# A change to a kernel

A Trainium2 kernel in raw Bass. Each change is traced through the code before it is run; then its result is given, and at the end why.

## The inputs

The reference program's inputs, by name, type and shape:

~~~text
L0_attn_x: float32 [4, 512, 128]
L0_attn_w_qkv: float32 [384, 128]
L0_attn_w_out: float32 [128, 128]
L0_attn_b_out: float32 [128]
L0_ffn_ln1_w: float32 [4, 128]
L0_ffn_ln2_w: float32 [4, 128]
L0_ffn_wq: float32 [4, 128, 1024]
L0_ffn_wk: float32 [4, 128, 256]
L0_ffn_wv: float32 [4, 128, 256]
L0_ffn_wo: float32 [4, 1024, 128]
L0_ffn_wr: float32 [4, 128, 8]
L0_ffn_wg: float32 [4, 8, 128, 256]
L0_ffn_wu: float32 [4, 8, 128, 256]
L0_ffn_wd: float32 [4, 8, 256, 128]
L1_attn_ln1_w: float32 [2, 128]
L1_attn_ln1_b: float32 [2, 128]
L1_attn_ln2_w: float32 [2, 128]
L1_attn_ln2_b: float32 [2, 128]
L1_attn_WQ: float32 [2, 8, 128, 16]
L1_attn_WK: float32 [2, 8, 128, 16]
L1_attn_WV: float32 [2, 8, 128, 16]
L1_attn_gn_w: float32 [2, 128]
L1_attn_gn_b: float32 [2, 128]
L1_attn_WG: float32 [2, 128, 128]
L1_attn_WO: float32 [2, 128, 128]
L1_attn_ffn_w1: float32 [2, 128, 512]
L1_attn_ffn_b1: float32 [2, 512]
L1_attn_ffn_w2: float32 [2, 512, 128]
L1_attn_ffn_b2: float32 [2, 128]
L1_ffn_W_A: float32 [8, 64, 128]
L1_ffn_W_B: float32 [8, 256, 64]
L1_ffn_W_up: float32 [8, 256, 128]
L1_ffn_W_down: float32 [8, 128, 256]
L2_attn_Wq: float32 [1024, 128]
L2_attn_Wk: float32 [1024, 128]
L2_attn_Wv: float32 [1024, 128]
L2_attn_Wo: float32 [128, 1024]
L2_attn_q_gamma: float32 [64]
L2_attn_q_beta: float32 [64]
L2_attn_k_gamma: float32 [64]
L2_attn_k_beta: float32 [64]
L2_ffn_Wq: float32 [128, 128]
L2_ffn_Wk: float32 [128, 128]
L2_ffn_Wv: float32 [128, 128]
L2_ffn_Wo: float32 [128, 128]
L2_ffn_bo: float32 [128]
L2_ffn_Wr: float32 [128, 8]
L2_ffn_We1: float32 [8, 128, 512]
L2_ffn_be1: float32 [8, 512]
L2_ffn_We2: float32 [8, 512, 128]
L2_ffn_be2: float32 [8, 128]
L2_ffn_ln1_g: float32 [128]
L2_ffn_ln1_b: float32 [128]
L2_ffn_ln2_g: float32 [128]
L2_ffn_ln2_b: float32 [128]
L3_attn_w_qkv: float32 [384, 128]
L3_attn_w_o: float32 [128, 128]
L3_ffn_weights: float32 [128, 128]
L3_ffn_scale: float32 [128]
L3_ffn_bias: float32 [128]
~~~

## The kernel

This version passes the check below. Parts that the changes do not touch are left out, as marked.

~~~python
import numpy as np
import concourse.bass as bass
from concourse import mybir
from contextlib import ExitStack, contextmanager, nullcontext
F32 = mybir.dt.float32
BF16 = mybir.dt.bfloat16
ACT = mybir.ActivationFunctionType
ALU = mybir.AluOpType
AX = mybir.AxisListType
B, S, D = 4, 512, 128
T = B * S
CH = 512
NC = T // CH
P = 128
L0_LAYERS, L1_LAYERS = 4, 2
class Memory:
    pass
@contextmanager
def stage(nc, names):
    with ExitStack() as held:
        sems = {n: held.enter_context(nc.semaphore(n)) for n in names.split()}
        with nc.Block() as block:
            yield block, sems
        for sem in sems.values():
            nc.gpsimd.sem_clear(sem)
        nc.all_engine_barrier()
class Chain:
    def __init__(self, eng, sem, per_round=0, round_=0):
        self.eng, self.sem, self.n, self.base = eng, sem, 0, round_ * per_round
        self.per_round = per_round
    def add(self, ins):
        ins.then_inc(self.sem, 1)
        self.n += 1
        return self.n
    def wait(self, n=None):
        self.eng.wait_ge(self.sem, self.base + (self.n if n is None else n))
    def link(self, ins):
        self.add(ins)
        self.wait()
    def close(self):
        assert self.n == self.per_round, (self.n, self.per_round)
def load_columns(nc, pairs):
    with stage(nc, "loaded") as (block, s):
        @block.sync
        def _(sp):
            for out, src in pairs:
                sp.dma_start(out, src).then_inc(s["loaded"], 16)
            sp.wait_ge(s["loaded"], 16 * len(pairs))
def norm_stage(nc, m, src, dst, eps, rms=False, weight=None, bias=None, clip=None,
# ... lines 50 to 54 left out
    with stage(nc, "clipped mean_ready centred squared var_ready log_ready rstd_ready v_step") as (block, s):
        @block.tensor
        def _(pe):
            if not rms:
                for c in range(NC):
                    if pre:
                        pe.wait_ge(s["clipped"], c + 1)
                    nc.tensor.matmul(mean_bank(c), m.mean_w[:], col(src, c), start=True, stop=True)\
                        .then_inc(s["mean_ready"], 1)
            for c in range(NC):
                pe.wait_ge(s["squared"], c + 1)
                nc.tensor.matmul(var_bank(c), m.mean_w[:], col(sq, c), start=True, stop=True)\
                    .then_inc(s["var_ready"], 1)
        @block.scalar
        def _(act):
            nc.scalar.preload_act_table_set("natural_log_exp_and_others")
            for c in range(NC):
                if rms and clip:
# ... lines 73 to 113 left out
def linear_attention_stage(nc, m, a):
    H, HD = 16, 8
    NT = S // P
# ... lines 117 to 119 left out
    kv = m.tmp2[:].rearrange("p (t n) -> p t n", t=8)
    ke = m.tmp3[:, 0:CH].rearrange("p (t n) -> p t n", t=NT)
    kvm = m.tmp3[:, 512:640]
    ksm = m.tmp3[:, 640:768]
# ... lines 124 to 126 left out
    with stage(nc, "q_ps kv_ps q_min q_exp k_min k_exp q_done k_done v_step sums_ps sums_done "
                   "num_ps o_done y_ps y_done") as (block, s):
        @block.tensor
        def _(pe):
            for b in range(B):
# ... lines 132 to 135 left out
                if b:
                    pe.wait_ge(s["k_done"], b)
                for t in range(NT):
                    last = nc.tensor.matmul(m.psum[:, 1 + t // 2, (t % 2) * 256:(t % 2) * 256 + 256],
                                            x[:, t * P:(t + 1) * P], w[:, 128:384], start=True, stop=True)
                last.then_inc(s["kv_ps"], 1)
                pe.wait_ge(s["k_done"], b + 1)
                for t in range(NT):
                    nc.tensor.matmul(m.psum[:, 3, 0:128], kv[:, t, 0:128], kv[:, t, 128:256],
                                     start=t == 0, stop=t == NT - 1)
                for t in range(NT):
                    last = nc.tensor.matmul(m.psum[:, 4, 0:128], kv[:, t, 0:128], m.ones[:],
                                            start=t == 0, stop=t == NT - 1)
                last.then_inc(s["sums_ps"], 1)
                pe.wait_ge(s["sums_done"], b + 1)
# ... lines 151 to 156 left out
        def _(act):
            nc.scalar.preload_act_table_set("natural_log_exp_and_others")
            for b in range(B):
                act.wait_ge(s["q_min"], b + 1)
                nc.scalar.activation(qe, qe, ACT.Exp).then_inc(s["q_exp"], 1)
                act.wait_ge(s["k_min"], b + 1)
                nc.scalar.activation(ke, ke, ACT.Exp).then_inc(s["k_exp"], 1)
        @block.vector
        def _(dve):
            step = Chain(dve, s["v_step"])
            kps = m.psum[:, 1:3, :].rearrange("p g (t n) -> p (g t) n", t=2)
            for b in range(B):
# ... lines 169 to 173 left out
                nc.vector.tensor_scalar(ke, kps[:, :, 0:128], 0.0, None, ALU.min).then_inc(s["k_min"], 1)
                nc.vector.tensor_copy(kv[:, 0:NT, 128:256], kps[:, :, 128:256])
                dve.wait_ge(s["q_exp"], b + 1)
                nc.vector.scalar_tensor_tensor(q, m.psum[:, 0, :], 0.0, qe, ALU.max, ALU.add).then_inc(s["q_done"], 1)
                dve.wait_ge(s["k_exp"], b + 1)
                nc.vector.scalar_tensor_tensor(kv[:, 0:NT, 0:128], kps[:, :, 0:128], 0.0, ke, ALU.max, ALU.add)\
                    .then_inc(s["k_done"], 1)
                dve.wait_ge(s["sums_ps"], b + 1)
# ... lines 182 to 192 left out
class SoftmaxShape:
    def __init__(self, rows, stacks, causal, rope, q_scale, y_scale):
# ... lines 195 to 200 left out
        self.at = {}
        for name, width in (("k", P), ("kr", P * rope), ("q", P * stacks), ("qr", P * stacks * rope),
                            ("v", self.v_cols), ("wo", P * stacks)):
            self.at[name] = at
            at += width
        self.cols = at
GROUPS = 4
UNITS = 16
def softmax_attention_stage(nc, m, sh, weights, first_group):
    NT = S // P
    tiles = lambda u: (tile(u) + 1) if sh.causal else NT
    C = sh.side_by_side
    head = lambda u: u // (C * NT) * C + u % C
    tile = lambda u: u % (C * NT) // C
    stack = lambda u: head(u) // sh.per_stack
    rows = lambda u: slice(head(u) % sh.per_stack * sh.rows, (head(u) % sh.per_stack + 1) * sh.rows)
    per_stack_units = sh.per_stack * NT
    PROJ = sh.stacks + 2
    V_STEPS = (1 + sh.stacks) * (1 if sh.rope else 0)
    T_BANK, O_BANK, W_BANK = 3, 5, 6
    steps = GROUPS * B
    FREE = 8
    TL, VL = 3, 4
    PROJ_AT = [8, 10, 12, 14][-PROJ:]
    def col(slot, name, k=0, width=P):
        return m.w[:, slot, sh.at[name] + k * P:sh.at[name] + k * P + width]
    hb = lambda slot: m.hb[:, slot, :]
    kT = lambda slot: m.tmp1[:, slot * CH:(slot + 1) * CH]
    qT = lambda slot, k: m.tmp2[:, (2 * slot + k) * CH:(2 * slot + k + 1) * CH]
    v = lambda slot: m.tmp1[:, 1024 + slot * CH:1024 + slot * CH + NT * sh.v_cols].rearrange("p (t n) -> p t n", t=NT)
    ropes = lambda i: m.tmp3[:, i * CH:(i + 1) * CH]
    oT = lambda k: m.tmp4[:, k * CH:(k + 1) * CH]
# ... lines 233 to 237 left out
    neg_max, row_sum, row_inv = m.small[:, 0:16], m.small[:, 16:32], m.small[:, 32:48]
    with stage(nc, "loaded0 loaded1 proj_ps proj_done s_ready max_ready exp_done inv_ready p_ready t_ready "
                   "pt_by_act pt_by_dve pv_done o_done y_ready y_done v_step") as (block, s):
        loaded = (s["loaded0"], s["loaded1"])
        def unit_of(n, j):
            return (n, j) if j < UNITS else (n + 1, j - UNITS)
        def wait_pt(eng, n, u):
            eng.wait_ge((s["pt_by_act"], s["pt_by_dve"])[u % 2], n * (UNITS // 2) + u // 2 + 1 + FREE)
        @block.sync
        def _(sp):
            def load(g, b, slot):
                sp.dma_start(m.w[:, slot, 0:sh.cols], weights[bass.ds(first_group + g, 1)].rearrange("o p n -> p (o n)"))\
                    .then_inc(loaded[slot], 16)
                sp.dma_start(hb(slot), m.h[:, bass.ds(b * CH, CH)]).then_inc(loaded[slot], 16)
# ... lines 252 to 263 left out
        def _(pe):
            def project(n, r, slot, k):
# ... lines 266 to 271 left out
                if k == PROJ - 1:
                    for t in range(NT):
                        last = nc.tensor.matmul(m.psum[:, W_BANK, t * sh.v_cols:(t + 1) * sh.v_cols],
                                                hb(slot)[:, t * P:(t + 1) * P],
                                                col(slot, "v", width=sh.v_cols), start=True, stop=True)
                else:
                    a, b = ("k", 0) if k == 0 else ("q", k - 1)
# ... lines 279 to 283 left out
            def scores(n, u, slot):
                if u == 0:
                    pe.wait_ge(s["proj_done"], PROJ * n + PROJ)
                pe.wait_ge(s["exp_done"], UNITS * n + u - s_before(u) + 1 + FREE)
                out, w = scores_ps(u), tiles(u) * P
                last = nc.tensor.matmul(out, qT(slot, stack(u))[rows(u), tile(u) * P:(tile(u) + 1) * P],
                                        kT(slot)[rows(u), 0:w], start=True, stop=not sh.causal)
                if sh.causal:
                    last = nc.tensor.matmul(out[:, w - P:w], m.ident_bf[:], m.causal_bf[:], start=False, stop=True)
                last.then_inc(s["s_ready"], 1)
            def transposes(n, u):
                pe.wait_ge(s["p_ready"], UNITS * n + u + 1)
                pe.wait_ge((s["pt_by_act"], s["pt_by_dve"])[u % 2], n * (UNITS // 2) + u // 2 + FREE)
                for t in range(tiles(u)):
                    last = nc.tensor.transpose(m.psum[:, T_BANK + u % 2, t * P:(t + 1) * P],
                                               p(u)[:, t * P:(t + 1) * P], m.ident[:])
                last.then_inc(s["t_ready"], 1)
            def values(n, u, slot):
                if (u + 1) % C:
                    return
                units = range(u + 1 - C, u + 1)
                if units[0] % per_stack_units == 0:
                    pe.wait_ge(s["o_done"], sh.stacks * n + stack(u) + 1)
                for i in units[-2:]:
                    wait_pt(pe, n, i)
                for t in range(tiles(u)):
                    for i in units:
                        c = slice(0, sh.rows) if sh.rope else rows(i)
                        last = nc.tensor.matmul(m.psum[rows(i), O_BANK, tile(i) * P:(tile(i) + 1) * P],
                                                v(slot)[:, t, c], pT(i)[:, t * P:(t + 1) * P],
                                                start=t == 0, stop=t == tiles(i) - 1)
                last.then_inc(s["pv_done"], C)
# ... lines 316 to 337 left out
        def _(act):
            nc.scalar.preload_act_table_set("natural_log_exp_and_others")
            def exponential(n, u):
                act.wait_ge(s["max_ready"], UNITS * n + u + 1)
                act.wait_ge(s["t_ready"], UNITS * n + u - 3 + FREE)
                nc.scalar.activation(p(u), scores_ps(u), ACT.Exp,
                                     bias=neg_max[:, u:u + 1], accum_out=row_sum[:, u:u + 1])\
                    .then_inc(s["exp_done"], 1)
            def evacuate(n, u):
                act.wait_ge(s["t_ready"], UNITS * n + u + 1 + FREE)
                act.wait_ge(s["pv_done"], UNITS * n + u - 2 * C + 1 + FREE)
                nc.scalar.copy(pT(u), m.psum[:, T_BANK + u % 2, 0:tiles(u) * P]).then_inc(s["pt_by_act"], 1)
            act.sem_inc(s["exp_done"], FREE)
            act.sem_inc(s["pt_by_act"], FREE)
            for j in range(VL):
                exponential(0, j)
# ... lines 354 to 363 left out
        def _(pool):
            def normalise(n, u):
                pool.wait_ge(s["inv_ready"], UNITS * n + u + 1)
                nc.gpsimd.tensor_tensor(p(u), p(u), row_inv[:, u:u + 1].to_broadcast([P, tiles(u) * P]), ALU.mult)\
                    .then_inc(s["p_ready"], 1)
            for j in range(VL - 1):
                normalise(0, j)
            with pool.Fori(0, steps // 2) as r:
                for slot in range(2):
                    for j in range(VL - 1, UNITS + VL - 1):
                        normalise(*unit_of(2 * r + slot, j))
        @block.vector
        def _(dve):
            w0, w1 = m.psum[:, W_BANK, :], m.psum[:, W_BANK + 1, :]
            def projected(n, slot, k, chain):
                dve.wait_ge(s["proj_ps"], PROJ * n + k + 1)
                if k == PROJ - 1:
                    last = nc.vector.tensor_copy(v(slot), w0[:, 0:NT * sh.v_cols].rearrange("p (t n) -> p t n", t=NT))
                elif sh.rope:
                    out, tab = (kT(slot), 0) if k == 0 else (qT(slot, k - 1), 2)
# ... lines 384 to 391 left out
            def maximum(n, u):
                dve.wait_ge(s["s_ready"], UNITS * n + u + 1)
                nc.vector.tensor_reduce(neg_max[:, u:u + 1], scores_ps(u), AX.X, ALU.max, negate=True)\
                    .then_inc(s["max_ready"], 1)
            def inverse(n, u):
                dve.wait_ge(s["exp_done"], UNITS * n + u + 1 + FREE)
                nc.vector.reciprocal(row_inv[:, u:u + 1], row_sum[:, u:u + 1]).then_inc(s["inv_ready"], 1)
            def evacuate(n, u):
                dve.wait_ge(s["t_ready"], UNITS * n + u + 1 + FREE)
                dve.wait_ge(s["pv_done"], UNITS * n + u - 2 * C + 1 + FREE)
                nc.vector.tensor_copy(pT(u), m.psum[:, T_BANK + u % 2, 0:tiles(u) * P]).then_inc(s["pt_by_dve"], 1)
            def step(r, slot, b):
                n = 2 * r + slot
                chain = Chain(dve, s["v_step"], V_STEPS, n + 1)
                for j in range(VL, UNITS + VL):
# ... lines 407 to 413 left out
                    if (j - VL) % per_stack_units == 0 and j > VL or last:
                        u = UNITS - 1 if last else j - VL - 1
                        dve.wait_ge(s["pv_done"], UNITS * n + u + 1 + FREE)
                        if stack(u) == 0:
                            dve.wait_ge(s["y_ready"], n + 1)
                        nc.vector.tensor_copy(oT(stack(u)), m.psum[:, O_BANK, :]).then_inc(s["o_done"], 1)
                dve.wait_ge(s["y_ready"], n + 1 + 1)
                xb = m.x[:, bass.ds(b * CH, CH)]
                nc.vector.scalar_tensor_tensor(xb, w0, sh.y_scale, xb, ALU.mult, ALU.add).then_inc(s["y_done"], 1)
                dve.wait_ge(s["y_done"], n + 2)
                chain.close()
            for name, credit in (("o_done", 1), ("y_done", 1), ("y_ready", 1), ("t_ready", FREE), ("pv_done", FREE),
                                 ("pt_by_dve", FREE)):
                dve.sem_inc(s[name], credit)
            chain = Chain(dve, s["v_step"], V_STEPS)
# ... lines 429 to 440 left out
NE, NT_ALL = 8, T // P
# ... lines 442 to 453 left out
        def _(pe):
            for t in range(NT_ALL):
                out = m.psum[:, 0, t * NE:(t + 1) * NE]
                if kind == "norm":
                    out = m.psum[:, t % 4, :]
                    if t >= 4:
                        pe.wait_ge(s["squared"], t - 3)
                nc.tensor.matmul(out, m.h[:, t * P:(t + 1) * P], m.w[:, 0, 0:n_w], start=True, stop=True)\
                    .then_inc(s["logits"], 1)
            pe.wait_ge(s["comb"], 1)
            nc.tensor.transpose(m.psum[:, 4, 0:128], comb, m.ident[:]).then_inc(s["comb_t"], 1)
# ... lines 465 to 494 left out
            def best(src, largest, onehot):
                link(nc.vector.tensor_reduce(largest, src, AX.X, ALU.max))
                link(nc.vector.tensor_tensor(eq, src, over_e(largest), ALU.is_ge))
                link(nc.vector.tensor_tensor(cand, eq, iota, ALU.mult))
                link(nc.vector.tensor_reduce(first, cand, AX.X, ALU.min))
                link(nc.vector.tensor_tensor(onehot, cand, over_e(first), ALU.is_equal))
# ... lines 501 to 524 left out
        def _(sp):
            sp.wait_ge(s["comb_s"], 1)
            sp.dma_start(scratch.rearrange("e (t k) -> (e t) k", k=P), m.big[:, 896:1024]).then_inc(s["stored"], 16)
            sp.wait_ge(s["stored"], 16)
class ExpertShape:
    def __init__(self, kind):
        self.kind = kind
        self.tiles = {"gated": 2, "lowrank": 2, "gelu": 4, "ffn": 4}[kind]
        wide = self.tiles * P
        parts = {"gated": (("g", wide), ("u", wide), ("d", wide)),
                 "lowrank": (("a", 64), ("g", wide), ("u", wide), ("d", wide)),
                 "gelu": (("g", wide), ("d", wide), ("b1", 4), ("b2", 1))}[{"ffn": "gelu"}.get(kind, kind)]
        self.at, at = {}, 0
        for name, width in parts:
            self.at[name] = at
            at += width
        self.cols = at
def experts_stage(nc, m, sh, weights, first, scratch):
    FT, LAG = sh.tiles, 2
    U = NC * FT
    PAIRS = 2 if sh.kind == "lowrank" else 3
    gelu, low = sh.kind in ("gelu", "ffn"), sh.kind == "lowrank"
    single = sh.kind == "ffn"
    SLOTS = 1 if single else 2
    rounds = lambda eng: nullcontext(0) if single else eng.Fori(0, NE // 2)
    per_load = 16 if single else 32
    w = lambda slot, name, f=0, width=P: m.w[:, slot, sh.at[name] + f * P:sh.at[name] + f * P + width]
    h = lambda c: m.h[:, c * CH:(c + 1) * CH]
    g_bank = lambda k: m.psum[:, 2 * (k % PAIRS), :]
# ... lines 554 to 559 left out
    part = lambda c: m.tmp3[:, c % 2 * CH:(c % 2 + 1) * CH]
    with stage(nc, "loaded0 loaded1 low_ps low_done gu_ps act_done h_done y_mm y_done acc_done") as (block, s):
        loaded = (s["loaded0"], s["loaded1"])
        @block.sync
        def _(sp):
            def load(e, slot):
                sp.dma_start(m.w[:, slot, 0:sh.cols], weights[bass.ds(first + e, 1)].rearrange("o p n -> p (o n)"))\
                    .then_inc(loaded[slot], 16)
                if single:
                    return
                sp.dma_start(m.gates[:, slot, :], scratch[bass.ds(e, 1)].to_broadcast([P, T])).then_inc(loaded[slot], 16)
            for slot in range(SLOTS):
                load(slot, slot)
            if single:
                return
            with sp.Fori(0, NE // 2 - 1) as r:
                for slot in range(2):
                    sp.wait_ge(s["acc_done"], NC * (2 * r + slot + 1) + 1)
                    load(2 * r + 2 + slot, slot)
        @block.tensor
        def _(pe):
            with rounds(pe) as r:
                for slot in range(SLOTS):
                    e = 2 * r + slot
                    pe.wait_ge(loaded[slot], per_load * r + per_load)
                    def low_rank(c):
                        if c >= 2:
                            pe.wait_ge(s["low_done"], NC * e + c - 1)
                        nc.tensor.matmul(low_bank(c), w(slot, "a", width=64), h(c), start=True, stop=True)\
                            .then_inc(s["low_ps"], 1)
                    for k in range(U + LAG):
                        c, f = k // FT, k % FT
                        if k < U:
                            if low and f == 0:
                                if c == 0:
                                    low_rank(0)
                                if c + 1 < NC:
                                    low_rank(c + 1)
                                pe.wait_ge(s["low_done"], NC * e + c + 1)
                            if k >= PAIRS:
                                pe.wait_ge(s["h_done"], U * e + k - PAIRS + 1)
                            if low:
                                last = nc.tensor.matmul(g_bank(k), w(slot, "g", f)[0:64], low_sb(c), start=True, stop=True)
                            else:
                                last = nc.tensor.matmul(g_bank(k), w(slot, "g", f), h(c), start=True, stop=True)
                            if not gelu:
                                last = nc.tensor.matmul(u_bank(k), w(slot, "u", f), h(c), start=True, stop=True)
                            last.then_inc(s["gu_ps"], 1)
                        k -= LAG
                        if k >= 0:
                            c, f = k // FT, k % FT
                            if f == 0:
                                pe.wait_ge(s["y_done"], NC * e + max(c - 1, 0) + 1)
                            pe.wait_ge(s["h_done"], U * e + k + 1)
                            nc.tensor.matmul(y_bank(c), w(slot, "d", f), hidden(k), start=f == 0, stop=f == FT - 1)\
                                .then_inc(s["y_mm"], 1)
        @block.scalar
        def _(act):
            with rounds(act) as r:
                for slot in range(SLOTS):
                    e = 2 * r + slot
                    for k in range(U):
                        act.wait_ge(s["gu_ps"], U * e + k + 1)
                        if gelu:
                            if k >= 3:
                                act.wait_ge(s["y_mm"], U * e + k - 2)
                            nc.scalar.activation(hidden(k), g_bank(k), ACT.Silu if single else ACT.Gelu, bias=w(slot, "b1")[:, k % FT:k % FT + 1])\
                                .then_inc(s["h_done"], 1)
                        else:
                            if k >= 3:
                                act.wait_ge(s["h_done"], U * e + k - 2)
                            nc.scalar.activation(gate_act(k), g_bank(k), ACT.Silu).then_inc(s["act_done"], 1)
        @block.vector
        def _(dve):
            dve.sem_inc(s["y_done"], 1)
            dve.sem_inc(s["acc_done"], 1)
            with rounds(dve) as r:
                for slot in range(SLOTS):
                    e = 2 * r + slot
                    def low_copy(c):
                        dve.wait_ge(s["low_ps"], NC * e + c + 1)
                        if c >= 2:
                            dve.wait_ge(s["gu_ps"], U * e + (c - 1) * FT)
                        nc.vector.tensor_copy(low_sb(c), low_bank(c)).then_inc(s["low_done"], 1)
                    for k in range(U + LAG):
                        if low and k < U and k % FT == 0:
                            if k == 0:
                                low_copy(0)
                            elif k // FT >= 1:
                                low_copy(k // FT)
                        if k < U and not gelu:
                            dve.wait_ge(s["act_done"], U * e + k + 1)
                            if k >= 3:
                                dve.wait_ge(s["y_mm"], U * e + k - 2)
                            nc.vector.tensor_tensor(hidden(k), gate_act(k), u_bank(k), ALU.mult).then_inc(s["h_done"], 1)
                        j = k - LAG
                        if j >= 0 and j % FT == FT - 1:
                            c = j // FT
                            dve.wait_ge(s["y_mm"], U * e + j + 1)
                            if c >= 2:
                                dve.wait_ge(s["acc_done"], NC * e + c)
                            else:
                                dve.wait_ge(s["acc_done"], NC * e + 1)
                            gate = m.gates[:, slot, c * CH:(c + 1) * CH]
                            if single:
                                last = nc.vector.tensor_scalar(part(c), y_bank(c), w(slot, "b2", width=1), None, ALU.add)
                            elif gelu:
                                last = nc.vector.scalar_tensor_tensor(part(c), y_bank(c), w(slot, "b2", width=1), gate,
                                                                      ALU.add, ALU.mult)
                            else:
                                last = nc.vector.tensor_tensor(part(c), y_bank(c), gate, ALU.mult)
                            last.then_inc(s["y_done"], 1)
        @block.gpsimd
        def _(pool):
            with rounds(pool) as r:
                for slot in range(SLOTS):
                    e = 2 * r + slot
                    for c in range(NC):
                        pool.wait_ge(s["y_done"], NC * e + c + 2)
                        acc = m.x[:, c * CH:(c + 1) * CH]
                        nc.gpsimd.tensor_tensor(acc, acc, part(c), ALU.add).then_inc(s["acc_done"], 1)
class CausalShape:
    def __init__(self, retention):
        self.retention = retention
        self.rows = 32 if retention else 64
        self.heads = P // self.rows
        self.groups = 2 if retention else 8
        names = "q qr k kr v wg wo" if retention else "q k v wo"
        self.at = {n: i * P for i, n in enumerate(names.split())}
        self.early = self.at["wo"]
        self.cols = len(self.at) * P + (2 if retention else 0)
def causal_attention_stage(nc, m, sh, weights, first_group, decays=None):
    NT, HEADS, G, ret = S // P, sh.heads, sh.groups, sh.retention
    U = HEADS * NT
    C = HEADS
    head, tile = (lambda u: u % C), (lambda u: u // C)
    width = lambda u: (NT - tile(u)) * P
    rows = lambda u: slice(head(u) * sh.rows, (head(u) + 1) * sh.rows)
    BANKS, O_BANK, STAT_BANK = 2, 3, 4 if ret else 6
    QK_BANK, V_BANK = (6, 6) if ret else (4, 2)
    LAG, FREE = 2, 8
    NORMS = 1 if ret else 2
    PROJ = 3 if ret else 2
    heads_of = lambda t: t.rearrange("p (h n) -> p h n", n=64)
    V_STEPS = 4
    steps = G * B
    late_load = 32 if ret else 16
    col = lambda slot, name: m.w[:, slot, sh.at[name]:sh.at[name] + P]
    wo = lambda slot: m.late[:, slot, 0:P]
    norm_column = lambda slot, i: m.late[:, slot, P + i:P + i + 1]
    hb = lambda slot: m.hb[:, slot, :]
    part = lambda t, i: t[:, i * CH:(i + 1) * CH]
    qT, kT = (lambda slot: part(m.tmp1, slot)), (lambda slot: part(m.tmp1, 2 + slot))
    v = lambda slot: part(m.tmp2, slot).rearrange("p (t n) -> p t n", t=NT)
    oT, gate = m.oT[:], lambda slot: part(m.tmp2, 2 + slot)
    sT_at = lambda u: (m.p[:, u % 4, :], part(m.big, u % 4))[u % (2 * C) // 4]
    sT = lambda u: sT_at(u)[:, 0:width(u)]
    sq, rstd = (lambda i: part(m.tmp3, i)), (lambda i: part(m.tmp3, 2 + i))
    stat_ps = lambda i: m.psum[:, STAT_BANK + i, :]
    s_bank = lambda u: m.psum[:, u % BANKS, 0:width(u)]
    FRONT = {3: "q", 5: "k", 7: "v", 9: "gate"} if ret else {2: "qk", 3: "v", 5: "variances"}
    xpos = lambda i: part(m.tmp4, i)
    table = lambda slot, u: (part(m.gates[:, slot, :], head(u))[:, 0:width(u)] if ret
                             else m.tri[:, 0:width(u)])
    qk_ps = (m.psum[:, QK_BANK, :], m.psum[:, QK_BANK + 1, :])
    block_mean = m.block16 if ret else m.block64
    with stage(nc, "early0 early1 late0 late1 weights_centred proj_ps proj_done raw_ready mean_ps centred squared var_ps log_ready rstd_ready "
                   "normed s_ready s_done pv_done o_done gate_ps gate_done y_ready y_done v_step") as (block, s):
        early, late = (s["early0"], s["early1"]), (s["late0"], s["late1"])
        @block.sync
        def _(sp):
            packed = lambda g, c: weights[bass.ds(first_group + g, 1)][:, :, c].rearrange("o p n -> p (o n)")
            def load_early(g, b, slot):
                sp.dma_start(m.w[:, slot, 0:sh.early], packed(g, slice(0, sh.early))).then_inc(early[slot], 16)
                sp.dma_start(hb(slot), m.h[:, bass.ds(b * CH, CH)]).then_inc(early[slot], 16)
            def load_late(g, slot):
                sp.dma_start(m.late[:, slot, 0:sh.cols - sh.early], packed(g, slice(sh.early, sh.cols)))\
                    .then_inc(late[slot], 16)
                if ret:
                    sp.dma_start(m.gates[:, slot, :], decays[bass.ds(g, 1)].rearrange("o p n -> p (o n)"))\
                        .then_inc(late[slot], 16)
            for slot in range(2):
                load_early(0, slot, slot)
                load_late(0, slot)
            sp.wait_ge(s["proj_done"], PROJ)
            if ret:
                sp.wait_ge(s["gate_ps"], 1)
            load_early(0, 2, 0)
            with sp.Fori(0, G) as g:
                for b in range(B):
                    n = 4 * g + b
                    sp.wait_ge(s["proj_done"], PROJ * (n + 2))
                    if ret:
                        sp.wait_ge(s["gate_ps"], n + 2)
                    load_early(g + (b + 3) // B, (b + 3) % B, (b + 1) % 2)
                    sp.wait_ge(s["y_ready"], n + 1)
                    load_late(g + (b + 2) // B, b % 2)
            for slot in range(2):
                sp.wait_ge(early[slot], 32 * (2 * G + 2 - slot))
                sp.wait_ge(late[slot], late_load * (2 * G + 1))
        def unit_of(n, j):
            return (n, j) if j < U else (n + 1, j - U)
        @block.tensor
        def _(pe):
            def mean(n, i, raw):
                pe.wait_ge(s["raw_ready"], NORMS * n + i + 1)
                nc.tensor.matmul(stat_ps(i), block_mean, raw, start=True, stop=True).then_inc(s["mean_ps"], 1)
            def variance(n, i):
                pe.wait_ge(s["squared"], NORMS * n + i + 1)
                nc.tensor.matmul(stat_ps(i), block_mean, sq(i), start=True, stop=True).then_inc(s["var_ps"], 1)
            def front(n, r, slot, what):
                if what in ("q", "qk"):
                    if ret:
                        pe.wait_ge(early[slot], 32 * r + 32)
                    else:
                        pe.wait_ge(s["weights_centred"], n + 1)
                        if not isinstance(n, int):
                            pe.wait_ge(s["normed"], NORMS * n)
                    if not isinstance(n, int):
                        pe.wait_ge(s["y_done"], n)
                        if ret:
                            pe.wait_ge(s["gate_done"], n)
                if what in ("q", "k", "qk"):
                    if what == "k":
                        pe.wait_ge(s["proj_done"], PROJ * n + 1)
                    for bank, name in enumerate({"q": ("q", "qr"), "k": ("k", "kr"), "qk": ("q", "k")}[what]):
                        last = nc.tensor.matmul(m.psum[:, QK_BANK + bank, :], col(slot, name), hb(slot),
                                                start=True, stop=True)
                    last.then_inc(s["proj_ps"], 1)
                elif what == "v":
                    if ret:
                        pe.wait_ge(s["proj_done"], PROJ * n + PROJ - 1)
                    for t in range(NT):
                        last = nc.tensor.matmul(m.psum[:, V_BANK, t * P:(t + 1) * P], hb(slot)[:, t * P:(t + 1) * P],
                                                col(slot, "v"), start=True, stop=True)
                    last.then_inc(s["proj_ps"], 1)
                elif what == "gate":
                    nc.tensor.matmul(m.psum[:, QK_BANK + 1, :], col(slot, "wg"), hb(slot), start=True, stop=True)\
                        .then_inc(s["gate_ps"], 1)
                else:
                    for i in range(2):
                        variance(n, i)
            def scores(n, u, slot):
                if u == 0:
                    pe.wait_ge(s["proj_done"], PROJ * n + PROJ)
                    if not ret:
                        pe.wait_ge(s["normed"], NORMS * n + NORMS)
                pe.wait_ge(s["s_done"], U * n + u - BANKS + 1 + FREE)
                t = tile(u)
                nc.tensor.matmul(s_bank(u), kT(slot)[rows(u), t * P:(t + 1) * P],
                                 qT(slot)[rows(u), t * P:CH], start=True, stop=True).then_inc(s["s_ready"], 1)
            def values(n, u, slot):
                if (u + 1) % C:
                    return
                if u == C - 1:
                    pe.wait_ge(s["o_done"], n + 1)
                pe.wait_ge(s["s_done"], U * n + u + 1 + FREE)
                t = tile(u)
                for i in range(u + 1 - C, u + 1):
                    last = nc.tensor.matmul(m.psum[rows(i), O_BANK, t * P:CH], v(slot)[:, t, rows(i)], sT(i),
                                            start=t == 0, stop=t == NT - 1)
                last.then_inc(s["pv_done"], C)
            for what in FRONT.values():
                front(0, 0, 0, what)
            for j in range(LAG):
                scores(0, j, 0)
            with pe.Fori(0, steps // 2) as r:
                for slot in range(2):
                    n = 2 * r + slot
                    for j in range(LAG, U + LAG):
                        scores(*unit_of(n, j), slot if j < U else 1 - slot)
                        values(n, j - LAG, slot)
                        if j in FRONT:
                            front(n + 1, r + slot, 1 - slot, FRONT[j])
                    if ret:
                        mean(n, 0, oT)
                        variance(n, 0)
                        pe.wait_ge(s["normed"], n + 1)
                    pe.wait_ge(s["o_done"], n + 2)
                    pe.wait_ge(s["proj_done"], PROJ * (n + 2))
                    pe.wait_ge(late[slot], late_load * (r + 1))
                    nc.tensor.matmul(m.psum[:, V_BANK, :], wo(slot), oT, start=True, stop=True)\
                        .then_inc(s["y_ready"], 1)
        @block.scalar
        def _(act):
            nc.scalar.preload_act_table_set("natural_log_exp_and_others")
            def norms(n, which, xs):
                for i, x in zip(which, xs):
                    if ret:
                        act.wait_ge(s["centred"], NORMS * n + i + 1)
                    elif i == 0:
                        act.wait_ge(s["proj_ps"], PROJ * n + 1)
                    nc.scalar.activation(sq(i), x, ACT.Square).then_inc(s["squared"], 1)
                for i in which:
                    act.wait_ge(s["var_ps"], NORMS * n + i + 1)
                    if not isinstance(n, int):
                        act.wait_ge(s["normed"], NORMS * n)
                    nc.scalar.activation(rstd(i), stat_ps(i), ACT.Ln, bias=m.eps5).then_inc(s["log_ready"], 1)
                    act.wait_ge(s["log_ready"], NORMS * n + i + 1)
                    nc.scalar.activation(rstd(i), rstd(i), ACT.Exp, scale=-0.5).then_inc(s["rstd_ready"], 1)
            def silu(n, slot):
                act.wait_ge(s["gate_ps"], n + 1)
                nc.scalar.activation(gate(slot), m.psum[:, QK_BANK + 1, :], ACT.Silu).then_inc(s["gate_done"], 1)
            if ret:
                silu(0, 0)
            else:
                norms(0, (0, 1), qk_ps)
            with act.Fori(0, steps // 2) as r:
                for slot in range(2):
                    n = 2 * r + slot
                    if ret:
                        silu(n + 1, 1 - slot)
                        act.wait_ge(s["s_ready"], U * n + 1)
                        norms(n, (0,), (oT,))
                    else:
                        norms(n + 1, (0, 1), qk_ps)
        @block.vector
        def _(dve):
            w0, w1 = m.psum[:, QK_BANK, :], m.psum[:, QK_BANK + 1, :]
            out_ps = m.psum[:, V_BANK, :]
            def centre(n, i, x):
                dve.wait_ge(s["mean_ps"], NORMS * n + i + 1)
                nc.vector.tensor_tensor(x, x, stat_ps(i), ALU.subtract).then_inc(s["centred"], 1)
            def scale(n, i, src, x, weight, bias, chain, slot):
                dve.wait_ge(s["rstd_ready"], NORMS * n + i + 1)
                chain.link(nc.vector.tensor_tensor(x, src, rstd(i), ALU.mult))
                last = nc.vector.tensor_scalar(x, x, weight, bias, ALU.mult, ALU.add)
                if ret:
                    chain.link(last)
                    last = nc.vector.tensor_tensor(x, x, gate(slot), ALU.mult)
                last.then_inc(s["normed"], 1)
            def front(n, r, slot, what, chain):
                if what in ("q", "k"):
                    i = "qk".index(what)
                    out = (qT(slot), kT(slot))[i]
                    dve.wait_ge(s["proj_ps"], PROJ * n + i + 1)
                    nc.vector.tensor_tensor(out, w0, xpos(2 * i), ALU.mult)
                    chain.link(nc.vector.tensor_tensor(m.rot[:], w1, xpos(2 * i + 1), ALU.mult))
                    nc.vector.tensor_tensor(out, out, m.rot[:], ALU.add).then_inc(s["proj_done"], 1)
                elif what == "qk":
                    dve.wait_ge(early[slot], 32 * r + 32)
                    w = heads_of(m.w[:, slot, 0:2 * P])
                    sums = m.small[:, 0:4]
                    chain.link(nc.vector.tensor_reduce(sums, w, AX.X, ALU.add))
                    chain.link(nc.vector.tensor_scalar(sums, sums, 1.0 / 64, None, ALU.mult))
                    nc.vector.tensor_tensor(w, w, sums.rearrange("p (h o) -> p h o", o=1).to_broadcast([P, 4, 64]),
                                            ALU.subtract).then_inc(s["weights_centred"], 1)
                elif what == "v":
                    dve.wait_ge(s["proj_ps"], PROJ * n + PROJ)
                    nc.vector.tensor_copy(v(slot), out_ps.rearrange("p (t n) -> p t n", t=NT))\
                        .then_inc(s["proj_done"], 1 if ret else 2)
                elif what == "variances":
                    for i, x in enumerate((qT(slot), kT(slot))):
                        scale(n, i, qk_ps[i], x, m.cols[:, 8 + 2 * i:9 + 2 * i], m.cols[:, 9 + 2 * i:10 + 2 * i], chain, slot)
            def weigh(n, r, u, slot):
                if ret and u == 0:
                    dve.wait_ge(late[slot], late_load * r + late_load)
                dve.wait_ge(s["s_ready"], U * n + u + 1)
                dve.wait_ge(s["pv_done"], U * n + u - 2 * C + 1 + FREE)
                nc.vector.tensor_tensor(sT(u), s_bank(u), table(slot, u), ALU.mult).then_inc(s["s_done"], 1)
            def step(r, slot, b):
                n = 2 * r + slot
                chain = Chain(dve, s["v_step"], V_STEPS, n + 1)
                for j in range(LAG, U + LAG):
                    if j in FRONT and FRONT[j] == "qk":
                        front(n + 1, r + slot, 1 - slot, "qk", chain)
                    if j - 1 in FRONT and FRONT[j - 1] != "qk":
                        front(n + 1, r + slot, 1 - slot, FRONT[j - 1], chain)
                    n_j, u = unit_of(n, j)
                    weigh(n_j, r if j < U else r + slot, u, slot if j < U else 1 - slot)
                dve.wait_ge(s["pv_done"], U * n + U + FREE)
                nc.vector.tensor_copy(oT, m.psum[:, O_BANK, :]).then_inc(s["o_done"], 1)
                if ret:
                    dve.wait_ge(s["o_done"], n + 2)
                    dve.sem_inc(s["raw_ready"], 1)
                    centre(n, 0, oT)
                    dve.wait_ge(s["gate_done"], n + 1)
                    dve.wait_ge(s["centred"], n + 1)
                    scale(n, 0, oT, oT, norm_column(slot, 0), norm_column(slot, 1), chain, slot)
                dve.wait_ge(s["y_ready"], n + 1)
                xb = m.x[:, bass.ds(b * CH, CH)]
                nc.vector.tensor_tensor(xb, out_ps, xb, ALU.add).then_inc(s["y_done"], 1)
                dve.wait_ge(s["y_done"], n + 2)
                chain.close()
            dve.sem_inc(s["o_done"], 1)
            dve.sem_inc(s["y_done"], 1)
            for name in ("s_done", "pv_done"):
                dve.sem_inc(s[name], FREE)
            chain = Chain(dve, s["v_step"], V_STEPS)
            for what in FRONT.values():
                front(0, 0, 0, what, chain)
            if ret:
                chain.n += 2
                dve.sem_inc(s["v_step"], 2)
            chain.close()
            for j in range(LAG):
                weigh(0, 0, j, 0)
            with dve.Fori(0, G) as g:
                for b in range(B):
                    step(2 * g + b // 2, b % 2, b)
def sign_projection_stage(nc, m, a):
    w = m.big[:, 0:128]
    y = lambda c: m.tmp1[:, c * CH:(c + 1) * CH]
    x = lambda c: m.x[:, c * CH:(c + 1) * CH]
    load_columns(nc, [(w, a["l3f_w"]), (m.cols[:, 0:2], a["l3f_scale_bias"])])
    with stage(nc, "signs y_ps v_step") as (block, s):
        @block.tensor
        def _(pe):
            pe.wait_ge(s["signs"], 1)
            for c in range(NC):
                nc.tensor.matmul(m.psum[:, c, :], w, x(c), start=True, stop=True).then_inc(s["y_ps"], 1)
        @block.vector
        def _(dve):
            link = Chain(dve, s["v_step"]).link
            link(nc.vector.tensor_scalar(w, w, 0.0, 2.0, ALU.is_ge, ALU.mult))
            link(nc.vector.tensor_scalar(w, w, -1.0, None, ALU.add))
            dve.sem_inc(s["signs"], 1)
            for c in range(NC):
                dve.wait_ge(s["y_ps"], c + 1)
                link(nc.vector.tensor_scalar(y(c), m.psum[:, c, :], m.cols[:, 0:1], m.cols[:, 1:2], ALU.mult, ALU.add))
                link(nc.vector.tensor_scalar(y(c), y(c), 100.0, -100.0, ALU.min, ALU.max))
                nc.vector.tensor_tensor(m.s[:, c * CH:(c + 1) * CH], x(c), y(c), ALU.add)
def build(nc, a, first=1, stages=99):
    with ExitStack() as held:
        def sb(name, shape, dt=F32):
            return held.enter_context(nc.sbuf_tensor(name, shape, dt))
        m = Memory()
        m.x, m.s, m.h = (sb(n, [P, T]) for n in ("x", "s", "h"))
        m.tmp1, m.tmp2, m.tmp3 = (sb(n, [P, T]) for n in ("tmp1", "tmp2", "tmp3"))
        m.tmp4 = sb("tmp4", [P, T])
        m.w = sb("w", [P, 2, 1536])
        m.hb = sb("hb", [P, 2, CH])
        m.p = sb("p", [P, 4, CH])
        m.gates = sb("gates", [P, 2, T])
        m.oT = sb("oT", [P, CH])
        m.late = sb("late", [P, 2, 258])
        m.rot = sb("rot", [P, CH])
        m.small = sb("small", [P, 512])
        m.const_bf = sb("const_bf", [P, 256], BF16)
        m.ident_bf, m.causal_bf = m.const_bf[:, 0:128], m.const_bf[:, 128:256]
        m.big = sb("big", [P, 2048])
        m.cols = sb("cols", [P, 64])
        m.const = sb("const", [P, CONST_COLS])
        m.psum = held.enter_context(nc.psum_tensor("psum", [P, 8, CH], F32))
        part = lambda name: m.const[:, CONST_AT[name]:CONST_AT[name] + dict(CONST_PARTS)[name]]
        m.mean_w, m.ones, m.ident, m.block8, m.block16, m.block64 = (
            part(n) for n in ("mean_w", "ones", "ident", "block8", "block16", "block64"))
        m.tri, m.iota8, m.eps5, m.eps6 = (part(n) for n in ("tri", "iota8", "eps5", "eps6"))
        m.eps = {1e-5: m.eps5, 1e-6: m.eps6}
        scratch = nc.dram_tensor("gates_by_expert", [NE, T], F32, kind="Internal").ap()
# ... lines 1010 to 1012 left out
            def _(dve):
                nc.vector.tensor_copy(m.ident_bf[:], m.ident[:])
                nc.vector.tensor_copy(m.causal_bf[:], part("causal"))
# ... lines 1016 to 1071 left out
            def _(sp):
                sp.dma_start(a["out"], m.x[:]).then_inc(s["stored"], 16)
                sp.wait_ge(s["stored"], 16)
CONST_PARTS = [("mean_w", 128), ("ones", 128), ("ident", 128), ("block8", 128), ("eps5", 1), ("eps6", 1), ("iota8", 8),
               ("block16", 128), ("block64", 128), ("tri", 512), ("causal", 128)]
CONST_AT = {n: sum(w for _, w in CONST_PARTS[:i]) for i, (n, _) in enumerate(CONST_PARTS)}
CONST_COLS = sum(w for _, w in CONST_PARTS)
def constants():
    i = np.arange(P)
    parts = {
# ... lines 1082 to 1087 left out
        "iota8": np.tile(np.arange(8.0) - 8, (P, 1)),
# ... lines 1089 to 1091 left out
def layout(i):
    return {
# ... lines 1094 to 1103 left out
        "l2a_qk": columns(*(np.tile(i["L2_attn_" + n], 2) for n in ("q_gamma", "q_beta", "k_gamma", "k_beta"))),
# ... lines 1105 to 1116 left out
def rows_to_columns(w):
    w = w.reshape(*w.shape[:-2], -1, P, w.shape[-1])
    return np.moveaxis(w, -3, -2).reshape(*w.shape[:-3], P, -1)
def l0f_attention_weights(i):
    L, HD = L0_LAYERS, 64
# ... lines 1122 to 1133 left out
def l0f_rope_tables():
    d = np.arange(P) % 64
    inv = (1.0 / np.float32(10000.0) ** (np.arange(0, 64, 2, dtype=np.float32) / np.float32(64))).astype(np.float32)
    ang = (np.arange(S, dtype=np.float32)[None, :] * inv[d % 32][:, None]).astype(np.float32)
    cos, sin = np.cos(ang), np.sin(ang) * np.where(d < 32, -1, 1)[:, None]
    return np.concatenate([cos, sin, cos / 8, sin / 8], 1).astype(np.float32)
def pad_heads(w, heads, head_dim, rows):
    w = w.reshape(*w.shape[:-1], heads, head_dim)
    w = np.concatenate([w, np.zeros((*w.shape[:-1], rows - head_dim), w.dtype)], -1)
    w = w.reshape(*w.shape[:-2], heads * rows // P, P)
    return np.moveaxis(w, -2, 0)
def padded_attention_weights(wq, wk, wv, wo):
    k, q, v = (pad_heads(w, 16, 8, 32) for w in (wk, wq, wv))
    o = np.moveaxis(pad_heads(wo.T, 16, 8, 32), -1, -2)
    out = np.concatenate([k, q, v, o], 2)
    return np.concatenate([out, out[:1]], 0)
def retention_weights(i):
    L = L1_LAYERS
    turned = np.arange(16) ^ 1
    flat = lambda w: w.transpose(0, 2, 1, 3)
    q, k, v = flat(i["L1_attn_WQ"]), flat(i["L1_attn_WK"]), flat(i["L1_attn_WV"])
    pad = lambda w: pad_heads(w.reshape(L, -1, D), 8, 16, 32)
    parts = [pad(q), pad(q[..., turned]), pad(k), pad(k[..., turned]), pad(v), pad(i["L1_attn_WG"]),
             pad(i["L1_attn_WO"].transpose(0, 2, 1)).swapaxes(-1, -2),
             pad(i["L1_attn_gn_w"][:, None]).swapaxes(-1, -2), pad(i["L1_attn_gn_b"][:, None]).swapaxes(-1, -2)]
    out = np.concatenate(parts, 3).transpose(1, 0, 2, 3).reshape(L * 2, P, -1)
    return np.concatenate([out, out[:1]], 0)
def xpos_tables():
    HD, half = 16, 8
    scale_vec = (np.arange(0, HD, 2) + 0.4 * HD) / (1.4 * HD)
    scale = scale_vec[None, :] ** (np.arange(S, dtype=np.float64) / 64)[:, None]
    ang = np.arange(S)[:, None] / 10000.0 ** (np.arange(half) / half)[None, :]
    sin, cos = np.sin(ang), np.cos(ang)
    sign = np.where(np.arange(HD) % 2 == 0, -1.0, 1.0)
    out = []
    for t, sg in ((cos * scale, 1), (sin * scale, sign), (cos / scale, 1), (sin / scale, sign)):
        t = (np.repeat(t, 2, axis=-1).astype(np.float32) * sg).T
        out.append(np.tile(np.concatenate([t, np.zeros((16, S))], 0), (4, 1)))
    return np.concatenate(out, 1).astype(np.float32)
def decay_tables():
    gammas = 1.0 - np.exp(np.linspace(np.log(1.0 / 32), np.log(1.0 / 64), 8))
    diff = (np.arange(S)[None, :] - np.arange(P)[:, None]).astype(np.float64)
    d = np.where(diff >= 0, gammas[:, None, None] ** np.maximum(diff, 0), 0.0)
    d = d.reshape(2, 4, P, S).transpose(0, 2, 1, 3).reshape(2, P, 4 * S).astype(np.float32)
    return np.concatenate([d, d[:1]], 0)
def l2_attention_weights(i):
    split = lambda w: w.T.reshape(D, 8, P).transpose(1, 0, 2)
    wo = i["L2_attn_Wo"].T.reshape(8, P, D)
    out = np.concatenate([split(i["L2_attn_Wq"]), split(i["L2_attn_Wk"]), split(i["L2_attn_Wv"]), wo], 2)
    return np.concatenate([out, out[:1]], 0)
def columns(*vectors):
    return np.stack([np.asarray(v).reshape(P) for v in vectors], 1)
def l1f_weights(i):
    swap = lambda w: w.transpose(0, 2, 1)
    wb = swap(i["L1_ffn_W_B"])
    wb = np.concatenate([wb, np.zeros_like(wb)], 1)
    return np.concatenate([swap(i["L1_ffn_W_A"]), wb, swap(i["L1_ffn_W_up"]),
                           rows_to_columns(swap(i["L1_ffn_W_down"]))], 2)
def biased(w1, w2, b1, b2):
    return np.concatenate([w1, rows_to_columns(w2), b1.reshape(-1, 4, P).transpose(0, 2, 1), b2[:, :, None]], 2)
STAGES = 99
FIRST = 1
def kernel(**inputs):
# ... lines 1197 to 1201 left out
    for name, value in layout(given).items():
        value = np.ascontiguousarray(value)
        arrays[name + "_dram"] = value
        args[name] = nc.dram_tensor(name + "_dram", value.shape, mybir.dt.from_np(value.dtype),
                                    kind="ExternalInput").ap()
    args["out"] = nc.dram_tensor("out_dram", [P, T], F32, kind="ExternalOutput").ap()
# ... lines 1208 to 1211 left out
~~~

## The check

Each version is built for the chip and then run in the instruction-level simulator with its race detector on. The run must end, and the outputs must be finite and agree with the reference within bounds. A version can fail by a data race, a semaphore race, a deadlock, NaN or inf, wrong values, a read of memory that it has not written, or a refusal by the build. The simulator fills memory that was never written with NaN and refuses most reads of bytes that still belong to an earlier tile.

## Change 1, to the kernel above

~~~diff
--- before.py
+++ after.py
@@ -692,12 +692,14 @@
     NT, HEADS, G, ret = S // P, sh.heads, sh.groups, sh.retention
     U = HEADS * NT
     C = HEADS
-    head, tile = (lambda u: u % C), (lambda u: u // C)
+    head = lambda u: u % C
+    tile = (lambda u: u // C) if ret else (lambda u: (0, 3, 1, 2)[u // C])
     width = lambda u: (NT - tile(u)) * P
     rows = lambda u: slice(head(u) * sh.rows, (head(u) + 1) * sh.rows)
-    BANKS, O_BANK, STAT_BANK = 2, 3, 4 if ret else 6
+    BANKS, O_BANK, STAT_BANK = (4 if ret else 2), 3, 4 if ret else 6
+    S_BANKS = (0, 1, 2, 5)[:BANKS]
     QK_BANK, V_BANK = (6, 6) if ret else (4, 2)
-    LAG, FREE = 2, 8
+    LAG, FREE = (4 if ret else 2), 8
     NORMS = 1 if ret else 2
     PROJ = 3 if ret else 2
     heads_of = lambda t: t.rearrange("p (h n) -> p h n", n=64)
@@ -716,7 +718,7 @@
     sT = lambda u: sT_at(u)[:, 0:width(u)]
     sq, rstd = (lambda i: part(m.tmp3, i)), (lambda i: part(m.tmp3, 2 + i))
     stat_ps = lambda i: m.psum[:, STAT_BANK + i, :]
-    s_bank = lambda u: m.psum[:, u % BANKS, 0:width(u)]
+    s_bank = lambda u: m.psum[:, S_BANKS[u % BANKS], 0:width(u)]
     FRONT = {3: "q", 5: "k", 7: "v", 9: "gate"} if ret else {2: "qk", 3: "v", 5: "variances"}
     xpos = lambda i: part(m.tmp4, i)
     table = lambda slot, u: (part(m.gates[:, slot, :], head(u))[:, 0:width(u)] if ret
@@ -817,7 +819,7 @@
                 t = tile(u)
                 for i in range(u + 1 - C, u + 1):
                     last = nc.tensor.matmul(m.psum[rows(i), O_BANK, t * P:CH], v(slot)[:, t, rows(i)], sT(i),
-                                            start=t == 0, stop=t == NT - 1)
+                                            start=u == C - 1, stop=u == U - 1)
                 last.then_inc(s["pv_done"], C)
             for what in FRONT.values():
                 front(0, 0, 0, what)
@@ -869,7 +871,7 @@
                     n = 2 * r + slot
                     if ret:
                         silu(n + 1, 1 - slot)
-                        act.wait_ge(s["s_ready"], U * n + 1)
+                        nc.scalar.preload_act_table_set("natural_log_exp_and_others")
                         norms(n, (0,), (oT,))
                     else:
                         norms(n + 1, (0, 1), qk_ps)
~~~

### Trace

1. The diff, hunk by hunk.
   - Hunk 1: `tile` for the non-retention case becomes `(0, 3, 1, 2)[u // C]`. For retention, `BANKS` goes 2 to 4 and `LAG` 2 to 4. `S_BANKS = (0, 1, 2, 5)[:BANKS]` is new.
   - Hunk 2: `s_bank` indexes through `S_BANKS`.
   - Hunk 3: the value matmuls take `start=u == C - 1, stop=u == U - 1` on bank 3.
   - Hunk 4: the ScalarE wait on `s_ready` at `U * n + 1` is replaced by a table-set preload before `norms`.

2. Permuted tiles, non-retention. `C` = 2 and `U` = 8, so units 0..7 have tiles 0,0,3,3,1,1,2,2 and widths 512, 128, 384, 256. `scores` computes `t = tile(u)` with keys `t*P:(t+1)*P` and queries `t*P:CH`, which is `(4-t)*128` columns. `s_bank(u)`, `sT(u)` and `table` all use `width(u)`, so the shapes agree. `values` writes `t * P:CH` from `v(slot)[:, t, rows(i)]`, again with the same `t`. All four key tiles are visited once. Does any unit write more columns of an sT buffer than are free? Each buffer is 512 wide and the first unit already uses all of it. The non-retention banks are `(0, 1)`, as before.

3. The new accumulation flags. Does the group still open on a write that covers the bank? At `u == C - 1` the units are 0..C-1, all tile 0, each writing columns 0:512 with `start` true. Their rows are 64 high in one case and 32 high in the other, hence distinct quadrants. The Trainium skill's PSUM page says that the starting matmul clears bits over the bank times the quadrants written, so heads do not clear one another. Later tiles, including tile 3 second, have `start` false and add onto columns whose bits tile 0 set. `u == U - 1` is 7 or 15, and that call is reached because `(u + 1) % C` is 0. The old `t == NT - 1` stop would have come early in the new order; the new one names the last unit. The sums are the same.

4. Banks in retention. `STAT_BANK` = 4 and `NORMS` = 1, so only `stat_ps(0)`, bank 4, is used. `QK_BANK` = 6 covers 6 and 7, `V_BANK` is 6 and `O_BANK` is 3. Bank 5 has no other user in this stage. Score reuse: `pe.wait_ge(s["s_done"], U * n + u - BANKS + 1 + FREE)`. For unit 4 this is 4-4+1+8 = 9, which is weigh 0 done over the credit 8, the reader of bank 0. For unit 7 it is 12, the reader of bank 5. The distance matches the bank count.

5. sT buffers with the longer lag. `u % (2 * C) // 4` with `C` = 4 gives eight buffers. `weigh` waits `pv_done` at `U * n + u - 2 * C + 1 + FREE`. For unit 8 this is 8-8+1+8 = 9, met after `values` of units 0..3 adds 4, giving 12. In the PE order, `values(n, 3)` follows `scores` of unit 7. Its wait is `s_done` >= 3+1+8 = 12, which needs weighs 0..3 only. No circular need appears among scores, weigh and values.

6. `LAG` also sets the loop bounds: `for j in range(LAG, U + LAG)`. In retention this is now 4..19, where it was 2..17. `FRONT` is `{3: "q", 5: "k", 7: "v", 9: "gate"}` and is not altered. On TensorE the test is `if j in FRONT`. Which keys are met? 5, 7 and 9 are met; 3 is below the first `j`. So the "q" front is never issued inside the loop; only the prologue `for what in FRONT.values()` issues it, for n = 0.

7. VectorE's test is `if j - 1 in FRONT`, with `j - 1` running 3..18. At j = 4 it meets key 3, so VectorE does run the "q" front for n + 1. The two engines no longer agree. The `V_STEPS` count still closes at 4: q 1, k 1, and 2 in `scale`. No builder assertion therefore exposes it.

8. First trip with numbers, n = 0.
   - TensorE prologue: the q, k and v fronts add three to `proj_ps`, giving 3. The gate adds `gate_ps` = 1. Scores 0..3 need `s_done` >= 5, 6, 7, 8, which the credit 8 satisfies.
   - VectorE prologue: `proj_done` reaches 3 (q 1, k 1, v 1), and weighs 0..3 bring `s_done` to 12.
   - VectorE, loop j = 4: `front(1, ..., "q")` executes `dve.wait_ge(s["proj_ps"], PROJ * n + i + 1)` = 3*1+0+1 = 4. The value is 3.
   - TensorE, j = 4: scores 4 passes at 9, values(0) returns, and 4 is not in `FRONT`. At j = 5, scores 5 needs 10 and passes. Then `front(1, ..., "k")` executes `pe.wait_ge(s["proj_done"], PROJ * n + 1)` = 4. The value is 3.

   Only VectorE raises `proj_done`, and it is stopped for `proj_ps` 4. Only TensorE raises `proj_ps`, and it is stopped for `proj_done` 4.

9. Can another engine release either one? ScalarE runs `silu(1, 1)`, which waits `gate_ps` >= 2. That comes from the TensorE front at j = 9, after the blocked wait. The sync engine passes `proj_done` >= 3 and `gate_ps` >= 1, loads slot 0, then waits `proj_done` >= 6. Neither increments `proj_ps` or `proj_done`, so all four queues stand still.

10. The ScalarE hunk. The removed wait only held back `norms`, whose first read of `oT` is still behind `act.wait_ge(s["centred"], NORMS * n + i + 1)`. The preload follows a Silu and precedes Square, Ln and Exp, so the needed set is active again. ScalarE runs its queue in order, so the Silu has already used its own set. In any case this code lies behind the stuck `gate_ps` wait.

11. Is there an earlier fault, before the hang? The prologue's four scores go to distinct banks, 0, 1, 2 and 5. Each weigh follows its `s_ready` count. The slot 0 reload follows `proj_done` 3 and `gate_ps` 1, the last readers of that weight and `hb` slot. Nothing there races. `build`'s calls are partly left out, but the retention branch exists with its own layouts, and the edit targets it.

12. Weighing. The tile order, the flags, the banks and the table preload all close. The skipped key 3 leaves TensorE and VectorE each waiting for count 4 of the other's semaphore in the first retention round, on every schedule. The forecast is a deadlock in the retention stage.

Verdict before the run: it deadlocks (chance of passing: 2 in 100).

### Result

The version deadlocked.

~~~text
DeadlockException: Deadlock detected!
simulate(): machine quiescent with 17 timeline(s) still parked — deadlock:
  Core 0: PE waits for DVE, DVE waits for PE.
  The program has branches, so an instruction said to be still to come may never run.
  Core 0: PE is stuck at I-3892 (Matmult, kernel.py:788): proj_done (Sem211) is 3 and must be >= 4. DVE I-4173 (TensorTensor, kernel.py:900) adds 1 on each pass of its loop, and DVE is stuck in that loop at I-4211; 14 more instructions would add to it.
  Core 0: DVE is stuck at I-4211 (TensorTensor, kernel.py:898): proj_ps (Sem210) is 3 and must be >= 4. PE I-3849 (Matmult, kernel.py:788) adds 1 on each pass of its loop, and PE is stuck in that loop at I-3892; 6 more instructions would add to it.
  Core 0: PL is stuck at I-4781 (EventSemaphore, just
~~~

## Trying a fix

Steps 6 to 8 found this: PE at kernel.py:788 needs `proj_done` 4 and DVE at kernel.py:898 needs `proj_ps` 4, both at 3. The PL line is cut. Every `FRONT` key must be at least `LAG`; moving them by 2 keeps `LAG` 4 and the old spacing.

~~~diff
--- before.py
+++ after.py
@@ -720,5 +720,5 @@
     stat_ps = lambda i: m.psum[:, STAT_BANK + i, :]
     s_bank = lambda u: m.psum[:, S_BANKS[u % BANKS], 0:width(u)]
-    FRONT = {3: "q", 5: "k", 7: "v", 9: "gate"} if ret else {2: "qk", 3: "v", 5: "variances"}
+    FRONT = {5: "q", 7: "k", 9: "v", 11: "gate"} if ret else {2: "qk", 3: "v", 5: "variances"}
     xpos = lambda i: part(m.tmp4, i)
     table = lambda slot, u: (part(m.gates[:, slot, :], head(u))[:, 0:width(u)] if ret
~~~

TensorE issues q, k, v and gate at `j` 5, 7, 9 and 11; VectorE takes the first three at 6, 8 and 10, so each count is raised before it is needed, and `v_step` still closes at 4. Scores of the next round start at `j` 16, after all fronts. The remaining risk lies in the parts the hang hid: the ScalarE preload inside the loop and bank 5. Both look sound in the printed code, so a pass is likely. Chance of passing: 88 in 100.

The patched version passed the check.

The run confirms that with keys 5, 7, 9 and 11 the program ends with correct outputs; the patched version was not run on a chip. It cures the fault: every projection is issued again, and no wait is added or loosened. Its projections come two `j` later than in the original kernel, with the lag of 4 kept. `LAG` at 3 would also meet key 3, but gives up part of the longer lag.

One point of the forecast is false: it lists bank 5 among "the parts the hang hid". The prologue's unit 3 already used bank 5 before the hang; only the reuse of that bank was hidden. The ScalarE preload was not tested alone.

## Why change 1 failed

The deciding rule comes from the code: in the retention case TensorE's `if j in FRONT` and VectorE's `if j - 1 in FRONT` have to meet the same keys. In the original kernel `LAG` = 2 protected these lines, because 3 lay inside 2 to 17. A chip would be harmed too (not run). The hang page of the Trainium skill lists unsatisfiable semaphore waits as a cause of kernel hangs.

The trace in hindsight. The forecast was right, and by the real cause. Steps 6 to 8 decided it, and they hold on recount. Step 11 leaned on the partly hidden `build` for the retention call, and the message confirms that this branch runs. The trace named no second fault. The permuted tile order, the flags on bank 3, the four score banks with bank 5, and the replaced ScalarE wait all stand unchanged in the patched version, so its pass supports steps 2 to 5 and 10 under the simulator, though no run tested these hunks alone. The call of the non-retention stage lies in left-out lines, so the support for the permuted tile order rests on that call being made.

To carry over. When a lag constant shifts a loop's first index, check every table keyed by that index on each engine: a key just below the new start can be skipped under `j in FRONT` and still met under `j - 1 in FRONT`.
